# Attention layer with top-8 mixture of experts on sorted token rows

A Trainium2 kernel in raw Bass, and a series of changes to it. Each change is traced through the code, then its result is given.

For each of 16 batches the kernel runs causal attention over 16 heads in four groups of four: the Tensor queue's `score` fills four PSUM banks, the Activation queue's `exp` writes `pT`, `pv` accumulates in `BANK_PV`, and `attention_out` evacuates that bank to DRAM. Between those steps the queues place odd jobs for the next batch, the routing of the previous one, and the split of expert weights into F16 high and low parts. `scatter` copies each token row, holding high and low halves, 32 weights and an id, into `xsort` at eight expert positions. Later `block_in` loads blocks of 256 sorted rows, the expert products run on them, and `add_rows` accumulates the results into `yacc`. Each engine has its own queue, and explicit semaphore counts order everything across queues.

## The inputs

The reference program's inputs, by name, type and shape:

~~~text
L0_attn_x: float32 [16, 512, 256]
L0_attn_wq: float32 [256, 256]
L0_attn_bq: float32 [256]
L0_attn_wk: float32 [256, 256]
L0_attn_bk: float32 [256]
L0_attn_wv: float32 [256, 256]
L0_attn_bv: float32 [256]
L0_attn_wp: float32 [256, 256]
L0_attn_bp: float32 [256]
L0_ffn_gate_w: float32 [32, 256]
L0_ffn_gate_up_w: float32 [32, 256, 256]
L0_ffn_down_w: float32 [32, 256, 128]
~~~

## The kernel

This version passes the check below. Parts that the changes do not touch are left out, as marked.

~~~python
from contextlib import ExitStack
import numpy as np
import concourse.bass as bass
import concourse.mybir as mybir
F32 = mybir.dt.float32
BF16 = mybir.dt.bfloat16
F16 = mybir.dt.float16
I32 = mybir.dt.int32
ALU = mybir.AluOpType
ACT = mybir.ActivationFunctionType
AX = mybir.AxisListType
P = 128
B, T, C = 16, 512, 256
H, D = 16, 16
E, F, TOPK = 32, 128, 8
NT = T // P
NC = C // P
NQ = H // 4
HALF = D // 2
EPS = 1e-5
NEG = -1e30
KS = 6 * D
KX = KS + 3
DV = D + 1
VW = NT * H * DV + D
MUNITS = [(3, h, 1) for h in range(4)] + [(2, h, 1) for h in range(4)] + [(1, 0, 2), (1, 2, 2), (0, 0, 4)]
NM = len(MUNITS)
SLOT_X = (0, 1)
SLOT_Q = (2, 3)
SLOT_V = (5, 6)
SLOT_K = (7, 8)
SLOT_PARTS = ((3, 4, 5, 6), (8, 9, 10, 12))
SLOT_DEN = 4
SLOT_RECIP = 6
SLOT_REC_OUT = 7
SLOT_REC_IN = 10
SLOT_NUM = 11
SLOT_DIVIDE = 16
SLOT_PROJECT = (18, 19)
SLOT_STATS = (19, 20)
SLOT_NORM = (20, 21, 22)
SLOT_X1 = (24, 25)
SLOT_SPLIT = 26
SLOT_ROUTER = 26
SLOT_RANK = 28
SLOT_WEIGHTS = 29
SLOT_TABLE = 10
SLOT_TABLE_OUT = 25
SLOT_TAILS = 27
STEPS = 32
LE = STEPS // NQ
PLACES = [(4, 0), (4, 2), (5, 0), (5, 2), (6, 0), (6, 2), (7, 0), (7, 2), (0, 0), (0, 2), (1, 0)]
MSLOT = {at: m for m, at in enumerate(PLACES)}
MHALF = 4
SPLIT, TURN, ROWS_K = (1, 2), (2, 2), 3
PREP_K = 2
BLK = 256
GROUPS = ((0, 12), (12, 16))
NG = len(GROUPS)
GMAX = max(hi - lo for lo, hi in GROUPS)
RS = [(hi - lo) * T + BLK for lo, hi in GROUPS]
NDUMMY = 32
NROW = [E * rs + NDUMMY * BLK for rs in RS]
MB = GMAX * T // BLK
NSLOT = [((hi - lo) * T * TOPK // BLK + E) // 2 for lo, hi in GROUPS]
SLOT0 = [sum(NSLOT[:g]) for g in range(NG + 1)]
S = SLOT0[-1]
LAG = 2
TWO_Y = 2 * STEPS
RW = 2 * C + 2 * E + 16
NJ = 4
TILES = [(SLOT0[g + 1] + 5, SLOT0[g + 2] + 3) for g in range(NG - 1)] + [(S + 6, S + 10)]
NK = TILES[-1][1]
ADD_LAG = LAG + 1
NXR = 14
NXT = 4
NYR = 6
NACC = 4
NREG = 8
RT = 11
VT = 7
WT = 4
TPARTS = [-(-2 * n // P) for n in NSLOT]
TB = [0]
# ... lines 85 to 93 left out
TILES_AT = plan()
RA = [(hi - lo) * T + BLK for lo, hi in GROUPS]
FILLS = [(g, j, n) for g in range(NG) for j in range(NJ) for n in range(RA[g] // (2 * P))]
GROUP_OF = [g for g in range(NG) for _ in range(NSLOT[g])]
def batch_group(b):
    return [g for g, (lo, hi) in enumerate(GROUPS) if lo <= b < hi][0]
def table_of(i):
    return [g for g, (lo, hi) in enumerate(GROUPS) if hi == i]
def y_bank(n):
    return (6, 7)[n % 2] if n // 2 >= TWO_Y else 7
def y_on_vector(n):
    return n % 2 == 1 and n // 2 + LAG < TILES[0][0]
def max_group(i, e):
    n = NQ * i + e // LE + (2 if e % LE >= MHALF else 1)
    return n if n < NQ * B else None
def prep_step(i, e):
    if e % LE != PREP_K:
        return None
    n = NQ * i + e // LE
    if n < E:
        return 0, n
    return (1, n - E) if n - E < 22 else None
def odd_plan():
    bank, at = {}, [0]
    def take(i, *job):
        bank[job] = 6 if i >= B else 4 + at[0] % 3
        at[0] += 1
# ... lines 121 to 133 left out
    for i in range(B + 2):
        for e in range(STEPS):
            g, k = e // LE, e % LE
            end, nxt = 1 <= i <= B, i <= B - 2
            for place in range(3):
# ... lines 139 to 158 left out
                if n is not None:
                    if (k, place) in MSLOT:
                        take(i, "max", n, MSLOT[k, place])
                    if (k, place) == TURN:
                        take(i, "turn", n)
            if prep_step(i, e):
                stage, p = prep_step(i, e)
                if p + E * stage in range(1, E + 1):
                    take(i, "gu", p + E * stage - 1)
                    take(i, "dn", p + E * stage - 1)
                if stage == 1 and p in (2, 3):
                    take(i, "fin", p - 2)
    return bank
ODD_BANK = odd_plan()
def odd_bank(*job):
    return ODD_BANK[job]
def build(nc, x, wq, bq, wk, bk, wv, bv, wp, bp, gate_w, gate_up_w, down_w,
          cos_t, sin_t, ident_h, mask_h, route_h, zeros_h, ids_h, out, NB=B):
    parts_dram = nc.dram_tensor("qk_parts", [B, 2, H * KS, T], BF16, kind="Internal").ap()
    att_dram = nc.dram_tensor("attention", [B, H, 2, D, T], F32, kind="Internal").ap()
    x1_dram = nc.dram_tensor("x1_scratch", [B, T, C], F32, kind="Internal").ap()
    rec_dram = nc.dram_tensor("reciprocals", [B, H, T], F32, kind="Internal").ap()
    xsort = [nc.dram_tensor(f"x_sorted{k}", [NROW[k], RW // 2], I32, kind="Internal").ap() for k in range(NG)]
    yacc = [[nc.dram_tensor(f"y_sum{k}_{j}", [RA[k], C], F32, kind="Internal").ap() for j in range(NJ)] for k in range(NG)]
    with ExitStack() as ctx:
        def sb(name, shape, dt=F32):
            return ctx.enter_context(nc.sbuf_tensor(name, shape, dt))
        def sem(name):
            return ctx.enter_context(nc.semaphore(name))
        gu_hi = sb("gu_hi", [P, E, NC, 2, F], F16)
        gu_lo = sb("gu_lo", [P, E, NC, 2, F], F16)
        dn = sb("dn", [P, E, 2, C], F16)
        wqT = sb("wqT", [P, NC, C])
        wkT = sb("wkT", [P, NC, C])
# ... lines 193 to 249 left out
        base = sb("base", [P, E])
        idx = sb("idx", [P, B, NT * TOPK], I32)
        ids = sb("ids", [P, B * NT], I32)
        zero = sb("zero", [P, 2 * C])
        cum = [eq[:, at:at + 16 + E] for at in (E * MB, E * MB + 16 + E)]
        nbk = eq[:, E * MB + 2 * (16 + E):E * MB + 2 * (16 + E) + E]
        cnt = lg2[:, 0, :]
        ind = lg2[:, 1, :]
        tab = sb("tab", [3, 2 * S], I32)
        ztab = sb("ztab", [1, NG, E], I32)
        xhl = sb("xhl", [P, NT, RW], F16)
        xhl_words = xhl[:, :, :].rearrange("p t c -> p (t c)")
        xhl_w = xhl_words.bitcast(F32).rearrange("p (t c) -> p t c", t=NT)[:, :, C:C + E]
        xhl_rows = xhl_words.bitcast(I32).rearrange("p (t c) -> p t c", t=NT)
        xhl_id = xhl_rows[:, :, C + E]
        prep = sb("prep", [P, 3 * C + 3 * E + 8])
        mxd, rinvb, rwide = (prep[:, k * C:(k + 1) * C] for k in range(3))
        mm = prep[:, 3 * C:3 * C + E]
        mgu = prep[:, 3 * C + E:3 * C + 3 * E].rearrange("p (e m) -> p e m", e=E)
        mx2 = prep[:, 3 * C + 3 * E:3 * C + 3 * E + 4].rearrange("p (r m) -> p r m", r=2)
        rcp = prep[:, 3 * C + 3 * E + 4:3 * C + 3 * E + 8].rearrange("p (r m) -> p r m", r=2)
        wv_nat, wp_nat = (pT[0][:, k, :].rearrange("p (m c) -> p m c", m=2) for k in range(2))
        gate_nat = pT[1][0:E, 0, 0:C]
        row_homes = [(qs[:, :, :, :].rearrange("p r h t -> p (r h t)"), 5), (ks[:, :, :, :].rearrange("p r h t -> p (r h t)"), 5),
                     (pT[1][:, :, :].rearrange("p h t -> p (h t)"), 2), (pbuf[:, :, :, :].rearrange("p r a t -> p (r a t)"), 2)]
        def row_views(dt, width):
            return [home.bitcast(dt)[:, k * 2 * width:(k + 1) * 2 * width].rearrange("p (m c) -> p m c", m=2)
                    for home, count in row_homes for k in range(count)]
        xnat = row_views(F16, RW)
        xw = [v[:, :, C:C + E] for v in row_views(F32, RW // 2)]
        xrows = row_views(I32, RW // 2)
        xid = [v[:, :, C + E:C + E + 1] for v in xrows]
        xT = pT[0][:, :, :].rearrange("p h t -> p (h t)").bitcast(F16).rearrange("p (r k t) -> p r k t", r=NXT, k=2 * NC)
        hf = vx[:, 0:2 * T].rearrange("p (r t) -> p r t", r=2)
        hh = vx[:, 2 * T:3 * T].bitcast(F16).rearrange("p (r t) -> p r t", r=2)
        hl = vx[:, 3 * T:4 * T].bitcast(F16).rearrange("p (r t) -> p r t", r=2)
        ysb = [home[:, k * 2 * C:(k + 1) * 2 * C].rearrange("p (m c) -> p m c", m=2)
               for home, count in ((work, 3), (xin[:, :, :].rearrange("p n c -> p (n c)"), 2), (yev, 1)) for k in range(count)]
        acc = [home.rearrange("p a b -> p (a b)").rearrange("p (j c) -> p j c", j=NJ)
               for home in (xTden[:, :, :], ynum[:, :, :], qf[:, :, :], x1[:, :, :])]
        fin = [home[:, k * C:(k + 1) * C] for home in (x1T[:, :, :].rearrange("p a t -> p (a t)"), xhl_words.bitcast(F32))
               for k in range(NT)]
        lmv = prep[:, 2 * C:2 * C + 4 * NT].rearrange("p (r k) -> p r k", r=2 * NT)
        lve, lrs = (prep[:, 2 * C + (4 + 2 * k) * NT:2 * C + (6 + 2 * k) * NT] for k in range(2))
        x1r = prep[:, 0:2 * C].rearrange("p (r c) -> p r c", r=2)
        ps = ctx.enter_context(nc.psum_tensor("ps", [P, 8, 512], F32))
        BANK_G, BANK_U, BANK_ST, BANK_PV, BANK_X = (0, 1), (2, 3), 0, 7, (4, 5)
# ... lines 297 to 319 left out
        s_rt = sem("s_rt"); s_le = sem("s_le"); s_rank = sem("s_rank"); s_val = sem("s_val"); s_idx = sem("s_idx"); s_w8 = sem("s_w8")
        s_scat = sem("s_scat"); s_tail = sem("s_tail")
        s_tcomp = sem("s_tcomp"); s_ttr = sem("s_ttr"); s_tab = sem("s_tab")
        s_hi = sem("s_hi"); s_lo = sem("s_lo")
        s_xs = [sem(f"s_xs{k}") for k in range(NXR)]
        s_xt = sem("s_xt"); s_xe = sem("s_xe")
        s_g = sem("s_g"); s_u = sem("s_u"); s_d = sem("s_d")
        s_th = sem("s_th"); s_t1 = sem("s_t1"); s_t2 = sem("s_t2"); s_hh = sem("s_hh"); s_h = sem("s_h")
        s_yc = [sem(f"s_yc{k}") for k in range(NYR)]
        s_zero = sem("s_zero"); s_id = sem("s_id")
        s_add = [sem(f"s_add{k}") for k in range(NJ)]
        s_ac = [sem(f"s_ac{k}") for k in range(NACC)]
        s_x1r = [sem("s_x1r0"), sem("s_x1r1")]
        s_cmb = sem("s_cmb"); s_ve2 = sem("s_ve2"); s_rs2 = sem("s_rs2"); s_nrm = sem("s_nrm")
        s_os = [sem(f"s_os{k}") for k in range(2 * NT)]
        N_CST = 16 * (3 + 4 + 3 + 2 + 1 + 1)
        N_WNAT = 16 * (4 + 3)
        N_SET = 16
        LN = 10
        def wait(eng, s, value):
            if value > 0:
                eng.wait_ge(s, value)
        def has(i, lo, hi):
            return lo <= i <= hi
        def rows_gu(r):
            return work[:, r * 512:(r + 1) * 512].rearrange("p (m c) -> p m c", m=2)
        def rows_dn(r):
            return work[:, 1024 + r * 256:1024 + (r + 1) * 256].rearrange("p (m f) -> p m f", m=2)
        def sizes(r):
            return (rinvb, rwide)[r]
        def scaled(r):
            return work[:, r * 512:(r + 1) * 512].rearrange("p (e c) -> p e c", e=2)
        def products(e, n):
            return dn[:, e:e + n, :, :].rearrange("p e a c -> p e (a c)").bitcast(F32)
        def load_rows(eng, e):
            eng.dma_start(rows_gu(e % 2), gate_up_w[e].rearrange("(m p) c -> p m c", p=P)).then_inc(s_row[e % 2], 16)
            eng.dma_start(rows_dn(e % 2), down_w[e].rearrange("(m p) f -> p m f", p=P)).then_inc(s_drow[e % 2], 16)
        def along(v, n):
            return v.rearrange("p (m o) -> p m o", o=1).to_broadcast([P, v.shape[1], n])
        def under(v, m):
            return v.rearrange("p (o n) -> p o n", o=1).to_broadcast([P, m, v.shape[1]])
        def value_columns(r, t, h):
            at = r * VW + t * H * DV + h * DV
            return vx[:, at:at + 2 * D]
# ... lines 364 to 384 left out
        def _(sp):
            for dst, src in ((ident[:, :], ident_h), (cosT[:, :], cos_t), (sinT[:, :], sin_t)):
                sp.dma_start(dst, src).then_inc(s_cst, 16)
            for dst, src in ((bqc, bq), (bkc, bk)):
                for r in range(2):
                    sp.dma_start(dst[:, r:r + 1], src.rearrange("(h r j o) -> r h j o", h=H, r=2, o=1)[r]).then_inc(s_cst, 16)
            for kc in range(NC):
                sp.dma_start(bvc[:, kc:kc + 1], bv.rearrange("(n p o) -> n p o", p=P, o=1)[kc]).then_inc(s_cst, 16)
# ... lines 393 to 397 left out
            for n, src in enumerate((wq, wk)):
                for r in range(2):
                    sp.dma_start(x1T[:, n, r * C:(r + 1) * C],
                                 src.rearrange("(h r j) c -> r h j c", h=H, r=2)[r]).then_inc(s_wnat, 16)
            sp.dma_start(wv_nat, wv.rearrange("(m p) c -> p m c", p=P)).then_inc(s_wnat, 16)
            sp.dma_start(wp_nat, wp.rearrange("(m p) c -> p m c", p=P)).then_inc(s_wnat, 16)
# ... lines 404 to 417 left out
            def max_rows(m):
                wait(sp, s_mr, m + 1)
                sp.dma_start(qs[KS:KX, m % 3, :, :], mrow[:, :]).then_inc(s_md[m % 3], 16)
# ... lines 421 to 432 left out
            def reciprocals_in(b):
# ... lines 434 to 437 left out
                for c in range(NC):
                    src = rec_dram[b][8 * c:8 * c + 8, :].rearrange("h (o t) -> h o t", o=1).to_broadcast([8, D, T])
                    sp.dma_start(xTden[:, c, :], src).then_inc(s_yd, 16)
            def numerators_in(b):
                wait(sp, s_rot, 4 * min(b + 3, NB))
# ... lines 443 to 445 left out
            def write_parts(b, n):
# ... lines 447 to 449 left out
                for half in range(2):
                    for at, count, part in runs:
                        src = pbuf[:, half, part:part + count, :] if n == 0 else \
                            pbuf[:, half, part:part + 1, :].to_broadcast([P, count, T])
                        sp.dma_start(dst[half][:, at:at + count, :], src).then_inc(s_qkw, 16)
            x_row = Table(sp, 1, [E * rs for rs in RS])
            tail_regs = [sp.alloc_register(f"tail_{k}") for k in range(NREG)]
# ... lines 457 to 464 left out
            def zero_sums(n):
                g, j, part = FILLS[n]
                if n == 0:
                    wait(sp, s_set, N_SET)
                dst = yacc[g][j][2 * P * part:2 * P * (part + 1), :].rearrange("(p a) c -> p (a c)", a=2)
                sp.dma_start(dst, zero[:, :]).then_inc(s_zero, 16)
            def block_in(n):
# ... lines 472 to 474 left out
                if n == 2 * SLOT0[g]:
                    wait(sp, s_scat, 512 * GROUPS[g][1])
                    wait(sp, s_tail, 16 * (NG + E * (g + 1)))
                if n == 0:
                    wait(sp, s_st, 64 * NB)
                if n == 10:
                    wait(sp, s_pv, 4 * NQ * NB)
                if n >= NXR:
                    wait(sp, s_add[(n - NXR) % NJ], 32 * ((n - NXR) // NJ + 1))
                src = xsort[g][bass.ds(x_row(n), BLK), :].rearrange("(p m) c -> p m c", m=2)
                sp.dma_start(xrows[n % NXR], src).then_inc(s_xs[n % NXR], 16)
            def sum_rows(q):
                b, t, r = q // NT, q % NT, q % NACC
                g = batch_group(b)
                if q == 0:
                    wait(sp, s_x1s, 16 * NB)
                    wait(sp, s_x1t, 2 * NB)
                    wait(sp, s_lo, NB)
                    wait(sp, s_prj, 2 * NB)
                    wait(sp, s_rcb, 1)
                    wait(sp, s_dlo, E // 2)
                if q == GROUPS[g][0] * NT:
                    for j in range(NJ):
                        wait(sp, s_add[j], 32 * (2 * SLOT0[g + 1] // NJ))
                wait(sp, s_cmb, 5 * (q - 2) + 3)
                sp.dma_start(x1r[:, q % 2, :], x1_dram[b, t * P:(t + 1) * P, :]).then_inc(s_x1r[q % 2], 16)
                at = (b - GROUPS[g][0]) * T + t * P
                for j in range(NJ):
                    sp.dma_start(acc[r][:, j, :], yacc[g][j][at:at + P, :]).then_inc(s_ac[r], 16)
# ... lines 504 to 569 left out
        def _(pool):
# ... lines 571 to 581 left out
            def scatter(b, t):
                g = batch_group(b)
                if t == 0:
                    wait(pool, s_scat, 512 * b)
                    nc.gpsimd.tensor_copy(xhl_id, ids[:, b * NT:(b + 1) * NT]).then_inc(s_id, 1)
                    wait(pool, s_id, b + 1)
                    wait(pool, s_idx, b + 1)
                    wait(pool, s_lo, b + 1)
                    wait(pool, s_w8, WT * (b + 1))
                for k in range(TOPK):
                    at = idx[:, b, t * TOPK + k:t * TOPK + k + 1]
                    pool.indirect_dma_start(xsort[g][:, :], bass.IndirectOffsetOnAxis(ap=at, axis=0),
                                            xhl_rows[:, t, :], None).then_inc(s_scat, 16)
            def add_rows(n):
                r, j = n % NYR, n % NJ
                if n == 0:
                    wait(pool, s_zero, 16 * len(FILLS))
                wait(pool, s_yc[r], 2 * (n // NYR + 1))
                wait(pool, s_add[j], 32 * (n // NJ))
                for m in range(2):
                    pool.indirect_dma_start(yacc[GROUP_OF[n // 2]][j][:, :], bass.IndirectOffsetOnAxis(ap=xid[n % NXR][:, m, :], axis=0),
                                            ysb[r][:, m, :], None, compute_op=ALU.add).then_inc(s_add[j], 16)
            def last_rsqrt(b):
                half = b % 2
# ... lines 606 to 610 left out
            load_x(1)
            pool.wait_ge(s_set, N_SET)
            def routing(i, e):
                if e == 0 and has(i, 2, NB + 1):
# ... lines 615 to 637 left out
        def _(pe):
# ... lines 639 to 647 left out
            odd = Odd()
            def xpose4(k, src):
                for n in range(4):
                    last = nc.tensor.transpose(ps[:, k, n * P:(n + 1) * P], src(n), ident[:, :])
                return last
            pe.wait_ge(s_cst, N_CST)
            pe.wait_ge(s_wnat, N_WNAT)
            pe.wait_ge(s_set, N_SET)
            for n, m in enumerate((0, 1)):
                xpose4(n, lambda k: x1T[:, m, (k % 2) * C + (k // 2) * P:(k % 2) * C + (k // 2) * P + P]).then_inc(s_wT, 1)
# ... lines 658 to 665 left out
            last.then_inc(s_bmm, 1)
            def prepare(stage, e):
                n = e + E * stage - 1
                if 0 <= n < E:
                    pe.wait_ge(s_scl, 2 * n + 2)
                    k = odd.take(s_slo, n + 1, "gu", n)
                    xpose4(k, lambda j: rows_gu(n % 2)[:, j % 2, (j // 2) * P:(j // 2) * P + P]).then_inc(s_str, 1)
                    pe.wait_ge(s_drow[n % 2], 16 * (n // 2 + 1))
                    k = odd.take(s_dev, 2 * n + 2, "dn", n)
                    for j in range(2):
                        last = nc.tensor.transpose(ps[:, k, j * P:(j + 1) * P], rows_dn(n % 2)[:, j, :], ident[:, :])
                    last.then_inc(s_dtr, 1)
                if stage == 1 and e in (2, 3):
                    if e == 2:
                        pe.wait_ge(s_dm, E)
                        k = odd.take(s_mid, 1, "fin", 0)
                    else:
                        pe.wait_ge(s_mid, 4)
                        k = odd.take(s_rb, 1, "fin", 1)
                    src = (mxd, rwide)[e - 2]
                    for j in range(2):
                        last = nc.tensor.transpose(ps[:, k, j * P:(j + 1) * P], src[:, j * P:(j + 1) * P], ident[:, :])
                    last.then_inc(s_fin, 1)
# ... lines 689 to 728 left out
            def score(i, g, k, a):
                m = NQ * i + g
                s, h, r = k // 2, 2 * (k % 2) + a, m % 3
                if k == 0:
                    wait(pe, s_md[r], 16 * (m // 3 + 1))
                wait(pe, s_exp, 16 * m + 2 * k + a - 3)
                n = T - s * P
                mmul(ps[:, BANK_ST + h, 0:n], ks[0:KX, r, h, s * P:(s + 1) * P], qs[0:KX, r, h, s * P:T],
                     start=True, stop=False)
                mmul(ps[:, BANK_ST + h, 0:P], identb[:, :], maskk[:, :], start=False, stop=True).then_inc(s_st, 1)
            def pv(i, g, s):
                wait(pe, s_exp, 64 * i + 16 * g + 4 * s + 4)
                if g == 0 and s == 0:
                    wait(pe, s_vx, 2 * (i + 1))
                if s == 0:
                    wait(pe, s_yv, NQ * i + g)
                for j in range(4):
                    last = mmul(ps[32 * j:32 * j + 32, BANK_PV, s * P:T], value_columns(i % 2, s, 4 * g + j),
                                pT[s % 2][:, j, 0:T - s * P],
                                start=(s == 0), stop=(s == NT - 1), tile_position=(0, 32 * j))
                last.then_inc(s_pv, 1)
# ... lines 750 to 794 left out
            def block_turn(n):
                if n >= 2 * S:
                    return
                k, r = BANK_X[n % 2], n % NXR
                wait(pe, s_xs[r], 16 * (n // NXR + 1))
                if n < 2:
                    wait(pe, *odd.last[k])
# ... lines 802 to 821 left out
                    def weights(w, kc):
                        return w[:, bass.ds(e, 1), kc, m, :].rearrange("p o f -> p (o f)")
# ... lines 824 to 827 left out
            def down(s, a):
# ... lines 829 to 845 left out
                last.then_inc(s_d, 1)
            def odd_job(i, e, place):
                end, nxt = has(i, 1, NB), has(i, 0, NB - 2)
                if place == 0 and e == SLOT_TABLE_OUT:
                    for t in table_of(i - 1):
                        table_transpose(t)
                if place == 1:
                    if e in SLOT_X and nxt:
                        p1_transpose(i + 1, SLOT_X.index(e))
                    if e in SLOT_Q and nxt:
                        p1_qk(i + 1, 0, SLOT_Q.index(e))
                    if e in SLOT_K and nxt:
                        p1_qk(i + 1, 1, SLOT_K.index(e))
                    if e in SLOT_V and nxt:
                        p1_v(i + 1, SLOT_V.index(e))
                    if e in SLOT_PROJECT and end:
                        project(i - 1, SLOT_PROJECT.index(e))
                    if e in SLOT_X1 and end:
                        x1_transpose(i - 1, SLOT_X1.index(e))
                    if e == SLOT_ROUTER and end:
                        router(i - 1)
                if place == 2 and e == SLOT_RANK and end:
                    rank(i - 1)
                k, n = e % LE, max_group(i, e)
                if n is not None:
                    if (k, place) in MSLOT:
                        max_unit(n, MSLOT[k, place])
                    if (k, place) == TURN:
                        max_transpose(n)
# ... lines 875 to 883 left out
            max_transpose(0)
            for m, (k, place) in enumerate(PLACES):
                if k >= MHALF:
                    max_unit(1, m)
            for i in range(NB):
                for e in range(STEPS):
                    g, k = e // LE, e % LE
                    score(i, g, k, 0)
                    odd_job(i, e, 0)
                    score(i, g, k, 1)
                    if e == 0 and i > 0:
                        pv(i - 1, NQ - 1, NT - 1)
                    if e > 0 and e % 2 == 0:
                        pv(i, (e - 1) // LE, (e - 1) % LE // 2)
                    odd_job(i, e, 1)
                    odd_job(i, e, 2)
                    if prep_step(i, e):
                        prepare(*prep_step(i, e))
            pv(NB - 1, NQ - 1, NT - 1)
            for n in range(2):
                block_turn(n)
            for k in range(S + LAG):
                i, e = NB + k // STEPS, k % STEPS
                odd_job(i, e, 0)
                if k < S:
                    block_turn(2 * k + 2)
                    gate_or_up(k, 0)
                if k >= LAG:
                    down(k - LAG, 0)
                odd_job(i, e, 1)
                if k < S:
                    block_turn(2 * k + 3)
# ... lines 916 to 920 left out
        def _(act):
            def actv(o, i, f, **k):
                return nc.scalar.activation(o, i, f, **k)
            act.wait_ge(s_set, N_SET)
            for n, dst in enumerate((wqT, wkT, wvT, wpT)):
                act.wait_ge(s_wT, n + 1)
                actv(dst[:, :, :].rearrange("p a b -> p (a b)"), ps[:, n, :], ACT.Copy).then_inc(s_wev, 1)
            act.wait_ge(s_wT, 5)
            actv(gateT[:, :, :].rearrange("p a b -> p (a b)"), ps[:, 4, 0:2 * E], ACT.Copy).then_inc(s_wev, 1)
            def scale_rows(stage, e):
                n = e + E * stage - 1
                if 0 <= n < E:
                    act.wait_ge(s_sv, 3 * n + 3)
                    for m in range(2):
                        actv(rows_gu(n % 2)[:, m, :], rows_gu(n % 2)[:, m, :], ACT.Copy,
                             scale=rcp[:, n % 2, m:m + 1]).then_inc(s_scl, 1)
            def prepare(stage, e):
                n = e + E * stage - 1
                if 0 <= n < E:
                    act.wait_ge(s_str, n + 1)
                    actv(gu_hi[:, n].rearrange("p a b f -> p (a b f)"), ps[:, odd_bank("gu", n), :], ACT.Copy).then_inc(s_shi, 1)
                    act.wait_ge(s_dtr, n + 1)
                    act.wait_ge(s_mm, n + 1)
                    actv(products(n, 1)[:, 0, :], ps[:, odd_bank("dn", n), 0:C], ACT.Copy, scale=mm[:, n:n + 1]).then_inc(s_dev, 1)
                    if n >= 2:
                        act.wait_ge(s_dm, n - 1)
                    actv(sizes(n % 2), ps[:, odd_bank("dn", n), 0:C], ACT.Abs, scale=mm[:, n:n + 1]).then_inc(s_dev, 1)
                    if n + 2 < E:
                        load_rows(act, n + 2)
                if stage == 1 and e == 3:
                    act.wait_ge(s_fin, 2)
                    actv(rinvb, ps[:, odd_bank("fin", 1), 0:C], ACT.Copy).then_inc(s_rb, 1)
                n = e - 5
                if stage == 1 and 0 <= n < E // 2:
                    act.wait_ge(s_dsc, n + 1)
                    actv(dn[:, 2 * n:2 * n + 2, 0, :], scaled(n % 2), ACT.Copy).then_inc(s_dhi, 1)
# ... lines 957 to 997 left out
            def exp(i, g, k, a):
                s, h = k // 2, 2 * (k % 2) + a
                n = T - s * P
                wait(act, s_st, 64 * i + 16 * g + 2 * k + a + 1)
                wait(act, s_pv, 4 * NQ * i + 4 * g + s - 1)
                actv(pT[s % 2][:, h, 0:n], ps[:, BANK_ST + h, 0:n], ACT.Exp,
                     scale=float(1.0 / np.sqrt(np.float32(D)))).then_inc(s_exp, 1)
            def upper_rows(b):
                wait(act, s_x1, NT * (b + 1))
                wait(act, s_scat, 512 * b)
                actv(xhl[:, :, 0:C], x1[:, :, :], ACT.Copy).then_inc(s_hi, 1)
            def attention_out(i, g):
                n = NQ * i + g
                wait(act, s_pv, 4 * (n + 1))
                wait(act, s_yw, 16 * n)
                actv(yev[:, :], ps[:, BANK_PV, :], ACT.Copy).then_inc(s_yv, 1)
                wait(act, s_yv, n + 1)
                act.dma_start(att_dram[i, 4 * g:4 * g + 4].rearrange("h w d t -> (h w d) t"), yev[:, :]).then_inc(s_yw, 16)
            expert = Table(act, 0, [E - 1] * NG)
            def block_copy(n):
# ... lines 1018 to 1022 left out
                wait(act, s_u, (n - NXT) // 2 + 1)
                actv(xT[:, n % NXT, :, :].rearrange("p k t -> p (k t)"), ps[:, BANK_X[n % 2], :].bitcast(F16), ACT.Copy).then_inc(s_xe, 1)
            def tanh(s):
                wait(act, s_g, s + 1)
# ... lines 1027 to 1034 left out
            def rows_copy(n):
# ... lines 1036 to 1042 left out
                for m in range(2):
                    actv(ysb[n % NYR][:, m, :], ps[:, y_bank(n), m * C:(m + 1) * C], ACT.Copy,
                         scale=xw[n % NXR][:, m, bass.ds(expert(n), 1)]).then_inc(s_yc[n % NYR], 1)
            for kc in range(NC):
                x_out(0, kc)
            part_copy(0, 0, 0)
            part_copy(0, 0, 1)
            part_copy(0, 1, 0)
            part_copy(0, 1, 1)
            for v in range(2):
                values(0, v)
            max_out(0)
            for i in range(NB):
                nxt, end = has(i, 0, NB - 2), has(i, 1, NB)
                for e in range(STEPS):
                    g, k = e // LE, e % LE
                    if k == 1 and (g > 0 or i > 0):
                        attention_out(*((i, g - 1) if g > 0 else (i - 1, NQ - 1)))
                    exp(i, g, k, 0)
                    if prep_step(i, e):
                        scale_rows(*prep_step(i, e))
                    if e > 0 and prep_step(i, e - 1):
                        prepare(*prep_step(i, e - 1))
                    exp(i, g, k, 1)
                    if e in SLOT_X and nxt:
                        x_out(i + 1, SLOT_X.index(e))
# ... lines 1069 to 1072 left out
                    for n in range(2):
                        if e in SLOT_PARTS[n][1:3] and nxt:
                            part_copy(i + 1, n, SLOT_PARTS[n][1:3].index(e))
                    if k == TURN[0] and max_group(i, e) is not None:
                        max_out(max_group(i, e))
                    if e == SLOT_NORM[2] and end:
# ... lines 1079 to 1109 left out
        def _(dve):
            V = nc.vector
            dve.wait_ge(s_cst, N_CST)
            V.tensor_copy(identb[:, :], ident[:, :]).then_inc(s_set, 1)
            V.tensor_copy(identh[:, :], ident[:, :]).then_inc(s_set, 1)
            V.tensor_copy(maskq[:, :], x1[:, 0, 0:P]).then_inc(s_set, 1)
            V.tensor_copy(maskk[:, :], x1[:, 1, 0:P]).then_inc(s_set, 1)
            V.tensor_scalar(before[:, :], x1[:, 0, 0:P], 0.0, None, ALU.is_lt).then_inc(s_set, 1)
            V.memset(ones[:, :], 1.0).then_inc(s_set, 1)
            V.memset(ks[KS:KX, :, :, :], 1.0).then_inc(s_set, 1)
            V.memset(vx[:, :], 1.0).then_inc(s_set, 1)
            V.memset(mhalf[:, :], -0.5).then_inc(s_set, 1)
            V.memset(zero[:, :], 0.0).then_inc(s_set, 1)
            V.memset(xhl[:, :, :], 0.0).then_inc(s_set, 1)
            V.memset(mk[:, 0:NT, :], 0.0).then_inc(s_set, 1)
            V.memset(mk[:, 2 * NT, :], 0.0).then_inc(s_set, 1)
            V.tensor_copy(base[:, :], base0[0]).then_inc(s_set, 1)
            for kc in range(NC):
                V.tensor_copy(x1[:, 2 + kc, 0:P], bvc[:, kc:kc + 1].to_broadcast([P, P])).then_inc(s_set, 1)
            dve.wait_ge(s_set, N_SET)
            dve.wait_ge(s_bmm, 1)
            V.tensor_tensor(bias[:, :], bias[:, :], ps[:, BANK_PV, 0:C], ALU.add).then_inc(s_bias, 1)
            def measure(stage, e):
                if stage == 0:
                    r = e % 2
                    dve.wait_ge(s_row[r], 16 * (e // 2 + 1))
                    V.tensor_reduce(mx2[:, r, :], rows_gu(r), axis=AX.X, op=ALU.max,
                                    apply_absolute_value=True).then_inc(s_sv, 1)
                    dve.wait_ge(s_sv, 3 * e + 1)
                    V.tensor_scalar_max(mgu[:, e, :], mx2[:, r, :], 1e-15).then_inc(s_sv, 1)
                    dve.wait_ge(s_sv, 3 * e + 2)
                    if e >= 2:
                        dve.wait_ge(s_scl, 2 * e - 2)
                    V.reciprocal(rcp[:, r, :], mgu[:, e, :]).then_inc(s_sv, 1)
                    V.scalar_tensor_tensor(out=mm[:, e:e + 1], in0=mgu[:, e, 0:1], scalar=4.0, in1=mgu[:, e, 1:2],
                                           op0=ALU.mult, op1=ALU.mult).then_inc(s_mm, 1)
            def prepare(stage, e):
                n = e + E * stage - 1
                if 0 <= n < E:
                    dve.wait_ge(s_shi, n + 1)
                    V.tensor_tensor(gu_lo[:, n].rearrange("p a b f -> p (a b f)"), ps[:, odd_bank("gu", n), :],
                                    gu_hi[:, n].rearrange("p a b f -> p (a b f)"), ALU.subtract).then_inc(s_slo, 1)
                    dve.wait_ge(s_dev, 2 * n + 2)
                    if n > 0:
                        dve.wait_ge(s_dm, n)
                    V.tensor_tensor(mxd, sizes(n % 2), mxd if n else sizes(0), ALU.max).then_inc(s_dm, 1)
                if stage == 1 and e == 2:
                    dve.wait_ge(s_fin, 1)
                    V.tensor_reduce(rinv[:, :], ps[:, odd_bank("fin", 0), 0:C].rearrange("p (m f) -> p m f", m=NC), axis=AX.X,
                                    op=ALU.max).then_inc(s_mid, 1)
                    dve.wait_ge(s_mid, 1)
                    V.tensor_scalar_max(rc[:, :], rinv[:, :], 1e-30).then_inc(s_mid, 1)
                    dve.wait_ge(s_mid, 2)
                    V.reciprocal(rinv[:, :], rc[:, :]).then_inc(s_mid, 1)
                    dve.wait_ge(s_mid, 3)
                    V.tensor_copy(rwide.rearrange("p (m f) -> p m f", m=NC), along(rinv[:, :], P)).then_inc(s_mid, 1)
                    V.tensor_scalar(mgh[:, :], mgu[:, :, 0], 0.5, None, ALU.mult).then_inc(s_mid, 1)
                n = e - 4
                if stage == 1 and 0 <= n < E // 2:
                    dve.wait_ge(s_rb, 1)
                    if n == 0:
                        V.reciprocal(rcb[:, :], rinvb).then_inc(s_rcb, 1)
                    if n >= 2:
                        dve.wait_ge(s_dlo, n - 1)
                    V.tensor_tensor(scaled(n % 2), products(2 * n, 2), under(rinvb, 2), ALU.mult).then_inc(s_dsc, 1)
                n = e - 5
                if stage == 1 and 0 <= n < E // 2:
                    dve.wait_ge(s_dhi, n + 1)
                    V.tensor_tensor(dn[:, 2 * n:2 * n + 2, 1, :], scaled(n % 2), dn[:, 2 * n:2 * n + 2, 0, :],
                                    ALU.subtract).then_inc(s_dlo, 1)
# ... lines 1180 to 1239 left out
            def rank_in(b):
                wait(dve, s_rank, b + 1)
                wait(dve, s_tcomp, TB[len([1 for lo, hi in GROUPS if hi <= b])])
                at = VT * b
                k = ps[:, odd_bank("rank", b), 0:(NT + 1) * E].rearrange("p (t e) -> p t e", t=NT + 1)
# ... lines 1245 to 1254 left out
            def router_weights(b):
# ... lines 1256 to 1263 left out
                step(V.reciprocal(sm[:, :], sm[:, :]))
                wait(dve, s_scat, 512 * b)
                step(V.tensor_tensor(xhl_w, le[:, :, :], along(sm[:, :], E), ALU.mult))
            def block_table(g, part):
# ... lines 1268 to 1323 left out
            def lower_rows(b):
                wait(dve, s_hi, b + 1)
                V.tensor_tensor(xhl[:, :, C:2 * C], x1[:, :, :], xhl[:, :, 0:C], ALU.subtract).then_inc(s_lo, 1)
            def gated(s):
                wait(dve, s_th, 2 * s + 2)
# ... lines 1329 to 1340 left out
            def rows_copy(n):
# ... lines 1342 to 1348 left out
                for m in range(2):
                    V.tensor_scalar(ysb[n % NYR][:, m, :], ps[:, y_bank(n), m * C:(m + 1) * C],
                                    xw[n % NXR][:, m, bass.ds(expert(n), 1)], None, ALU.mult).then_inc(s_yc[n % NYR], 1)
            def total(q):
                a, at, r = fin[q % (2 * NT)], 5 * q, q % 2
                if q == 0:
                    wait(dve, s_scat, 512 * NB)
                wait(dve, s_ac[q % NACC], 16 * NJ * (q // NACC + 1))
                wait(dve, s_os[q % (2 * NT)], 16 * (q // (2 * NT)))
# ... lines 1358 to 1380 left out
            def divide(b, c):
                wait(dve, s_yd, 64 * (b + 1))
                V.tensor_tensor(ynum[:, c, :], ynum[:, c, :], xTden[:, c, :], ALU.mult).then_inc(s_yn, 1)
            def odd_job(i, e, place):
                end, nxt = has(i, 1, NB), has(i, 0, NB - 2)
                if place == 0 and e == SLOT_TABLE_OUT:
                    for t in table_of(i - 1):
                        table_out(t)
                if place == 1:
                    if e in SLOT_Q and nxt:
                        rope(i + 1, 0, SLOT_Q.index(e))
                    if e in SLOT_K and nxt:
                        rope(i + 1, 1, SLOT_K.index(e))
                    if e in SLOT_PROJECT and end:
                        ln_add(i - 1, SLOT_PROJECT.index(e))
                    if e == SLOT_ROUTER and end:
                        router_in(i - 1)
                if place == 2 and e == SLOT_RANK and end:
                    rank_in(i - 1)
                k, n = e % LE, max_group(i, e)
                if n is not None:
                    if (k, place) in MSLOT:
                        reduce_unit(n, MSLOT[k, place])
                    if (k, place) == SPLIT:
                        split_max(n)
# ... lines 1406 to 1431 left out
                    router_mask(i - 1)
                if e == SLOT_WEIGHTS:
                    router_weights(i - 1)
            def end_of_routing(i, e):
                if 0 <= e - SLOT_TABLE < 4:
                    for t in table_of(i - 1):
                        block_table(t, e - SLOT_TABLE)
            for i in range(NB):
                for e in range(STEPS):
                    for place in range(3):
                        odd_job(i, e, place)
                    for n in range(2):
                        if i < NB - 1:
                            if e == SLOT_PARTS[n][0]:
                                rotate(i + 1, n)
                            if e == SLOT_PARTS[n][1]:
                                rest(i + 1, n)
                            if e == SLOT_PARTS[n][2]:
                                last_part(i + 1, n)
                    if i > 0:
                        end_of_batch(i, e)
                    if i > 1:
                        end_of_routing(i, e)
                    if prep_step(i, e):
                        measure(*prep_step(i, e))
                    if e > 0 and prep_step(i, e - 1):
                        prepare(*prep_step(i, e - 1))
            for k in range(NK):
                i, e = NB + k // STEPS, k % STEPS
# ... lines 1461 to 1481 left out
def tables():
    i = np.arange(HALF, dtype=np.float32)
    alpha = (np.float32(1.0) / np.power(np.float32(10000.0), np.float32(2.0) * i / np.float32(D))).astype(np.float32)
    ang = np.arange(T, dtype=np.float32)[:, None] * alpha
    rows = np.tile(ang.T, (H, 1))
    cos_t, sin_t = np.cos(rows).astype(np.float32), np.sin(rows).astype(np.float32)
    r = np.arange(P)
    above = np.where(r[None, :] > r[:, None], np.float32(NEG), np.float32(0))
    route = np.concatenate([r[:, None], r[:, None] + P] + [np.tile(np.arange(E) * rs + 1, (P, 1)) for rs in RS] +
                           [np.tile(np.arange(MB) * BLK, (P, 1))], 1)
    zeros = np.zeros((NG, BLK, RW // 2), np.int32)
    for g, (lo, hi) in enumerate(GROUPS):
        zeros[g, :, C + E] = (hi - lo) * T + np.arange(BLK)
    first = np.array([GROUPS[batch_group(b)][0] for b in range(B)])
    ids = ((np.arange(B) - first)[None, :, None] * T + np.arange(NT)[None, None, :] * P + r[:, None, None]).reshape(P, B * NT)
    return {"cos_t": cos_t, "sin_t": sin_t, "ident_h": np.eye(P, dtype=np.float32),
            "mask_h": np.ascontiguousarray(np.stack([above, above.T])),
            "route_h": np.ascontiguousarray(route.astype(np.float32)),
            "zeros_h": zeros, "ids_h": np.ascontiguousarray(ids.astype(np.int32))}
_INS = ["L0_attn_x", "L0_attn_wq", "L0_attn_bq", "L0_attn_wk", "L0_attn_bk", "L0_attn_wv", "L0_attn_bv",
        "L0_attn_wp", "L0_attn_bp", "L0_ffn_gate_w", "L0_ffn_gate_up_w", "L0_ffn_down_w"]
def kernel(**inputs):
    import concourse.bacc as _bacc
    from concourse.bass_utils import run_bass_kernel_spmd as _run
    nc = _bacc.Bacc("TRN2", target_bir_lowering=False, num_devices=1, dynamic_dma_scratch_size=8192)
    arrays = {name: np.ascontiguousarray(inputs[name]) for name in _INS}
    arrays.update(tables())
    args = [nc.dram_tensor(name, a.shape, mybir.dt.from_np(a.dtype), kind="ExternalInput").ap()
            for name, a in arrays.items()]
    out = nc.dram_tensor("out", (B, T, C), F32, kind="ExternalOutput").ap()
# ... lines 1512 to 1514 left out
~~~

## The check

Each version is built for the chip and then run in the instruction-level simulator with its race detector on. The run must end, and the outputs must be finite and agree with the reference within bounds. A version can fail by a data race (a PSUM bank conflict among them), a semaphore race, a deadlock, NaN or inf, wrong values, a read of memory that it has not written, or a refusal by the build. The simulator fills memory that was never written with NaN and refuses most reads of bytes that still belong to an earlier tile.

## Change 1, to the kernel above

~~~diff
--- before.py
+++ after.py
@@ -1056,7 +1056,7 @@
                 nxt, end = has(i, 0, NB - 2), has(i, 1, NB)
                 for e in range(STEPS):
                     g, k = e // LE, e % LE
-                    if k == 1 and (g > 0 or i > 0):
+                    if k == 2 and (g > 0 or i > 0):
                         attention_out(*((i, g - 1) if g > 0 else (i - 1, NQ - 1)))
                     exp(i, g, k, 0)
                     if prep_step(i, e):
@@ -1143,12 +1143,15 @@
                     V.reciprocal(rcp[:, r, :], mgu[:, e, :]).then_inc(s_sv, 1)
                     V.scalar_tensor_tensor(out=mm[:, e:e + 1], in0=mgu[:, e, 0:1], scalar=4.0, in1=mgu[:, e, 1:2],
                                            op0=ALU.mult, op1=ALU.mult).then_inc(s_mm, 1)
-            def prepare(stage, e):
+            def lower_weights(stage, e):
                 n = e + E * stage - 1
                 if 0 <= n < E:
                     dve.wait_ge(s_shi, n + 1)
                     V.tensor_tensor(gu_lo[:, n].rearrange("p a b f -> p (a b f)"), ps[:, odd_bank("gu", n), :],
                                     gu_hi[:, n].rearrange("p a b f -> p (a b f)"), ALU.subtract).then_inc(s_slo, 1)
+            def prepare(stage, e):
+                n = e + E * stage - 1
+                if 0 <= n < E:
                     dve.wait_ge(s_dev, 2 * n + 2)
                     if n > 0:
                         dve.wait_ge(s_dm, n)
@@ -1438,8 +1441,11 @@
                         block_table(t, e - SLOT_TABLE)
             for i in range(NB):
                 for e in range(STEPS):
-                    for place in range(3):
-                        odd_job(i, e, place)
+                    odd_job(i, e, 0)
+                    if e > 0 and prep_step(i, e - 1):
+                        lower_weights(*prep_step(i, e - 1))
+                    odd_job(i, e, 1)
+                    odd_job(i, e, 2)
                     for n in range(2):
                         if i < NB - 1:
                             if e == SLOT_PARTS[n][0]:
~~~

On the Activation queue `attention_out` moves from `k == 1` to `k == 2`, and on the Vector queue the `gu_lo` subtraction becomes `lower_weights`, run before `odd_job(i, e, 1)`. Two things are to be checked: whether `lower_weights`' wait on `s_shi` can always be met without later Vector work, and whether `attention_out` still reads `BANK_PV` and raises `s_yv` with no wait cycle among `pv` and `exp`.

`lower_weights` waits for `s_shi` at `n + 1`, raised by the Activation queue's `prepare` when it writes `gu_hi`. That copy needs `s_str` at `n + 1` from the Tensor queue's `prepare`, queued one step earlier at `k == 2`. The transpose needs `s_scl` at `2 * n + 2`, two increments per expert from `scale_rows`, which waits for `s_sv` at `3 * n + 3`. `measure` raised those three on the Vector queue, nine steps before `lower_weights`. So every printed link leads back to Vector work already queued ahead of `lower_weights`.

`attention_out` for `n` = 4i+g-1 waits for `s_pv` at `4 * (n + 1)`, reached by `pv(i, g-1, 3)`, queued on Tensor at `k == 0` of group g. That `pv` needs only the exps of group g-1. At `k == 2` Tensor queues `pv(i, g, 0)`, which needs `s_yv` at 4i+g and the four exps of `k` 0 and 1. Activation queues both before `exp(i, g, 2, 0)`, whose `s_pv` count 16i+4g the same `pv(i, g-1, 3)` supplies. `BANK_PV` is read between two groups, with no circle.

Verdict: it passes the check.

Result: the version passed the check.

## Change 2, to the kernel above

~~~diff
--- before.py
+++ after.py
@@ -178,7 +178,7 @@
     att_dram = nc.dram_tensor("attention", [B, H, 2, D, T], F32, kind="Internal").ap()
     x1_dram = nc.dram_tensor("x1_scratch", [B, T, C], F32, kind="Internal").ap()
     rec_dram = nc.dram_tensor("reciprocals", [B, H, T], F32, kind="Internal").ap()
-    xsort = [nc.dram_tensor(f"x_sorted{k}", [NROW[k], RW // 2], I32, kind="Internal").ap() for k in range(NG)]
+    xsort = [nc.dram_tensor(f"x_sorted{k}", [NROW[k], RW], F16, kind="Internal").ap() for k in range(NG)]
     yacc = [[nc.dram_tensor(f"y_sum{k}_{j}", [RA[k], C], F32, kind="Internal").ap() for j in range(NJ)] for k in range(NG)]
     with ExitStack() as ctx:
         def sb(name, shape, dt=F32):
@@ -260,8 +260,7 @@
         xhl = sb("xhl", [P, NT, RW], F16)
         xhl_words = xhl[:, :, :].rearrange("p t c -> p (t c)")
         xhl_w = xhl_words.bitcast(F32).rearrange("p (t c) -> p t c", t=NT)[:, :, C:C + E]
-        xhl_rows = xhl_words.bitcast(I32).rearrange("p (t c) -> p t c", t=NT)
-        xhl_id = xhl_rows[:, :, C + E]
+        xhl_id = xhl_words.bitcast(I32).rearrange("p (t c) -> p t c", t=NT)[:, :, C + E]
         prep = sb("prep", [P, 3 * C + 3 * E + 8])
         mxd, rinvb, rwide = (prep[:, k * C:(k + 1) * C] for k in range(3))
         mm = prep[:, 3 * C:3 * C + E]
@@ -277,8 +276,7 @@
                     for home, count in row_homes for k in range(count)]
         xnat = row_views(F16, RW)
         xw = [v[:, :, C:C + E] for v in row_views(F32, RW // 2)]
-        xrows = row_views(I32, RW // 2)
-        xid = [v[:, :, C + E:C + E + 1] for v in xrows]
+        xid = [v[:, :, C + E:C + E + 1] for v in row_views(I32, RW // 2)]
         xT = pT[0][:, :, :].rearrange("p h t -> p (h t)").bitcast(F16).rearrange("p (r k t) -> p r k t", r=NXT, k=2 * NC)
         hf = vx[:, 0:2 * T].rearrange("p (r t) -> p r t", r=2)
         hh = vx[:, 2 * T:3 * T].bitcast(F16).rearrange("p (r t) -> p r t", r=2)
@@ -482,7 +480,7 @@
                 if n >= NXR:
                     wait(sp, s_add[(n - NXR) % NJ], 32 * ((n - NXR) // NJ + 1))
                 src = xsort[g][bass.ds(x_row(n), BLK), :].rearrange("(p m) c -> p m c", m=2)
-                sp.dma_start(xrows[n % NXR], src).then_inc(s_xs[n % NXR], 16)
+                sp.dma_start(xnat[n % NXR], src).then_inc(s_xs[n % NXR], 16)
             def sum_rows(q):
                 b, t, r = q // NT, q % NT, q % NACC
                 g = batch_group(b)
@@ -591,7 +589,7 @@
                 for k in range(TOPK):
                     at = idx[:, b, t * TOPK + k:t * TOPK + k + 1]
                     pool.indirect_dma_start(xsort[g][:, :], bass.IndirectOffsetOnAxis(ap=at, axis=0),
-                                            xhl_rows[:, t, :], None).then_inc(s_scat, 16)
+                                            xhl[:, t, :], None).then_inc(s_scat, 16)
             def add_rows(n):
                 r, j = n % NYR, n % NJ
                 if n == 0:
@@ -1489,9 +1487,9 @@
     above = np.where(r[None, :] > r[:, None], np.float32(NEG), np.float32(0))
     route = np.concatenate([r[:, None], r[:, None] + P] + [np.tile(np.arange(E) * rs + 1, (P, 1)) for rs in RS] +
                            [np.tile(np.arange(MB) * BLK, (P, 1))], 1)
-    zeros = np.zeros((NG, BLK, RW // 2), np.int32)
+    zeros = np.zeros((NG, BLK, RW), np.float16)
     for g, (lo, hi) in enumerate(GROUPS):
-        zeros[g, :, C + E] = (hi - lo) * T + np.arange(BLK)
+        zeros.view(np.int32)[g, :, C + E] = (hi - lo) * T + np.arange(BLK)
     first = np.array([GROUPS[batch_group(b)][0] for b in range(B)])
     ids = ((np.arange(B) - first)[None, :, None] * T + np.arange(NT)[None, None, :] * P + r[:, None, None]).reshape(P, B * NT)
     return {"cos_t": cos_t, "sin_t": sin_t, "ident_h": np.eye(P, dtype=np.float32),
~~~

The sorted-row path, from `zeros_h` and `xhl` through `xsort` to `xnat`, is declared as RW F16 elements per row where it was RW // 2 I32 words. Two things are to be checked: whether both sides of every transfer touching `xsort` agree in dtype and row length, and whether the int32 ids and fp32 weights reach `xid` and `xw` with bits and offsets unchanged.

`xsort` has rows of `RW` = 592 F16 elements. `scatter` sends `xhl[:, t, :]`, 128 rows of 592 F16, and `block_in` fills `xnat[n % NXR]`, two such rows per partition, from 256 rows. `zeros_h` has the same row and takes its ids through `zeros.view(np.int32)`. Dtypes and lengths agree on both sides.

Words 256 to 287 of a row are fp32 weights and word 288 is the id, in `xhl_w` and `xhl_id` as in `xw` and `xid`, so the offsets hold. As F16 these words are columns 512 to 577. The low half of a nonzero weight is the last 16 bits of an fp32 mantissa and can take any pattern. Of 65,536 patterns, 2,046, about one in 32, have all five F16 exponent bits set and a nonzero fraction, which is NaN.

A transfer in `scatter` carries the weights of 128 tokens, so its `xhl` operand, taken as F16 numbers, almost certainly contains NaN, and the check fails there. On a chip a copy between equal dtypes would move the bits unharmed; only the simulator's rule is broken.

Verdict: it produces NaN or inf.

Result: the version produced NaN or inf.

~~~text
NonfiniteError: xhl has 32 nan elements, 0.04222972972972973%
~~~

## Change 3, on top of change 1

~~~diff
--- before.py
+++ after.py
@@ -891,10 +891,10 @@
                     score(i, g, k, 0)
                     odd_job(i, e, 0)
                     score(i, g, k, 1)
-                    if e == 0 and i > 0:
+                    if e == 1 and i > 0:
                         pv(i - 1, NQ - 1, NT - 1)
-                    if e > 0 and e % 2 == 0:
-                        pv(i, (e - 1) // LE, (e - 1) % LE // 2)
+                    if e > 1 and e % 2 == 1:
+                        pv(i, (e - 2) // LE, (e - 2) % LE // 2)
                     odd_job(i, e, 1)
                     odd_job(i, e, 2)
                     if prep_step(i, e):
@@ -1056,7 +1056,7 @@
                 nxt, end = has(i, 0, NB - 2), has(i, 1, NB)
                 for e in range(STEPS):
                     g, k = e // LE, e % LE
-                    if k == 2 and (g > 0 or i > 0):
+                    if k == 1 and (g > 0 or i > 0):
                         attention_out(*((i, g - 1) if g > 0 else (i - 1, NQ - 1)))
                     exp(i, g, k, 0)
                     if prep_step(i, e):
~~~

The Tensor queue issues each `pv` of its batch loop one step later, at odd `e`, and the Activation queue's `attention_out` returns from `k == 2` to `k == 1`. Two things are to be checked: whether `attention_out`'s wait on `s_pv` can be met before the Tensor queue needs a later `exp`, and whether the `s_pv` counts in `exp` still keep each `pT[s % 2]` block intact until its `pv` has read it.

`attention_out` at `k == 1` waits for `s_pv` at 16i+4g, which `pv(i, g-1, 3)` reaches. Tensor now queues that `pv` at `k == 1` of group g, behind `score(i, g, 1, 1)`. The score waits for `s_exp` at 16m, with `m` = 4i+g, and the `pv` needs 64i+16g, the same number. Activation has by then queued exps up to 16m+2, ahead of `attention_out`, so no later `exp` is needed. `pv(i, g, 0)` at `k == 3` then finds `s_yv` at 4i+g from that `attention_out`, so `BANK_PV` is read before it is restarted.

The `pv` calls keep their order, so each count in `exp` names the same call. For `s` = 0 to 3 it waits for 16i+4g-1, +0, +1 and +2: the previous readers of `pT[s % 2]`, `pv` blocks 2 and 3 of group g-1, then 0 and 1 of g. Tensor queues these at `k` 7, 1, 3 and 5, each before the scores of the exps that wait, at `k` 0, 2, 4 and 6. Each block survives until it is read.

Verdict: it passes the check.

Result: the version passed the check.
